# A change to a kernel

A Trainium2 kernel in raw Bass. Each change is traced through the code before it is run; then its result is given, and at the end why.

## The inputs

From the reference program:

~~~python
kernel_name = 'mk_xattn_ffn_d2_seqx_r4_824b05'
~~~

The reference program's inputs, by name, type and shape:

~~~text
x: float32 [16, 100, 256]
ctx_1024: float32 [16, 361, 256]
L0_xattn_Wq: float32 [256, 256]
L0_xattn_bq: float32 [256]
L0_xattn_Wk: float32 [256, 256]
L0_xattn_bk: float32 [256]
L0_xattn_Wv: float32 [256, 256]
L0_xattn_bv: float32 [256]
L0_xattn_Wo: float32 [256, 256]
L0_xattn_bo: float32 [256]
L0_ffn_gate_w: float32 [8, 256]
L0_ffn_expert_bias: float32 [8]
L0_ffn_w_up: float32 [8, 352, 256]
L0_ffn_w_down: float32 [8, 256, 352]
L0_ffn_shared_w_up: float32 [352, 256]
L0_ffn_shared_w_down: float32 [256, 352]
L1_xattn_W_q: float32 [256, 256]
L1_xattn_W_k: float32 [256, 256]
L1_xattn_W_v: float32 [256, 256]
L1_xattn_W_o: float32 [256, 256]
L1_ffn_weight: float32 [256, 256]
L1_ffn_bias: float32 [256]
~~~

## The kernel

This version passes the check below. Parts that the changes do not touch are left out, as marked.

~~~python
import concourse.bass as bass
from concourse import mybir
from contextlib import ExitStack
F32 = mybir.dt.float32
BF16 = mybir.dt.bfloat16
I32 = mybir.dt.int32
ALU = mybir.AluOpType
ACT = mybir.ActivationFunctionType
AX = mybir.AxisListType
BATCH, TOK, KEYS, DM = 16, 100, 361, 256
NH, HD = 16, 16
P = 128
# ... lines 13 to 56 left out
        self.off, self.par = off, off % 2
    def n(self, per_batch, more=0):
        return self.off * per_batch + more
class Step:
    def __init__(self, off):
        self.off = off
    def batch(self, lag):
        b = self.off - lag
        return Batch(b) if 0 <= b < BATCH else None
FIRST_STEP, LAST_STEP = -1, 18
def step_has(off, lag):
    return 0 <= off - lag < BATCH
# ... lines 69 to 94 left out
def attention_ffn_kernel(nc, a, out):
    with ExitStack() as ctx:
# ... lines 97 to 173 left out
        early_loaded, wv0_loaded, late_loaded = sem("early_loaded"), sem("wv0_loaded"), sem("late_loaded")
        zeroed = sem("zeroed")
        x_loaded, ctx_loaded, ctx1_loaded, stored = sem("x_loaded"), sem("ctx_loaded"), sem("ctx1_loaded"), sem("stored")
        moe_staged, moe_cast = sem("moe_staged"), sem("moe_cast")
        wff_loaded, wff_scaled, wff_rounded, wff_binade = sem("wff_loaded"), sem("wff_scaled"), sem("wff_rounded"), sem("wff_binade")
        wff_y, wff_full, wff_ready = sem("wff_y"), sem("wff_full"), sem("wff_ready")
        dve_chain, gp_chain = sem("dve_chain"), sem("gp_chain")
        sp_settled = sem("sp_settled")
        pe_settled, dve_settled, gp_settled = sem("pe_settled"), sem("dve_settled"), sem("gp_settled")
        s0_full, v1_ready, s0_read, nb0_ready = sem("s0_full"), sem("v1_ready"), sem("s0_read"), sem("nb0_ready")
        r_ready, e0_ready, er_ready, w0_ready = sem("r_ready"), sem("e0_ready"), sem("er_ready"), sem("w0_ready")
        s1_full, nb1_ready, e1_ready = sem("s1_full"), sem("nb1_ready"), sem("e1_ready")
        c0_full, c1_full, cx0_ready, cx1_ready = sem("c0_full"), sem("c1_full"), sem("cx0_ready"), sem("cx1_ready")
        c_cleared = sem("c_cleared")
        ct0_ready, ct1_ready, c0_turned, c1_turned = sem("ct0_ready"), sem("ct1_ready"), sem("c0_turned"), sem("c1_turned")
        mv_ready = [sem(f"mv_ready{n}") for n in range(4)]
        xn_ready = [sem(f"xn_ready{n}") for n in range(4)]
        rstd_ready = sem("rstd_ready")
        x1_ready, xb_ready, x3b_ready = sem("x1_ready"), sem("xb_ready"), sem("x3b_ready")
        qb0_ready, qb1_ready, k1_ready = sem("qb0_ready"), sem("qb1_ready"), sem("k1_ready")
        k1_swapped, q1_swapped = sem("k1_swapped"), sem("q1_swapped")
        gates_ready = sem("gates_ready")
        xe0p_ready, xe0_ready, xe1_ready, hs_ready, h_ready = sem("xe0p_ready"), sem("xe0_ready"), sem("xe1_ready"), sem("hs_ready"), sem("h_ready")
        scale_ready, y_ready, binade_ready, xd_ready, x4_ready = sem("scale_ready"), sem("y_ready"), sem("binade_ready"), sem("xd_ready"), sem("x4_ready")
        LAST_AT = 2
        def pt0_of(k):
# ... lines 200 to 211 stand in the diff
            at = TILE_AT.get(TICKS * st.off + k - behind)
            return (at[0], st.off - at[1]) if at else None
        def s1_of(st, k):
            return second(st, k, 0)
        def e1_of(st, k):
            return second(st, k, 1)
        def pt1_of(st, k):
            return second(st, k, 2)
        def alone(b):
            return b.off + 2 >= BATCH
        plan_a, plan_b = [], []
        plan_a += [("k1a", 1), ("v1_0", 1), ("v1_1", 1), ("cx1T", 3), ("k0a", -1), ("xn1T", 1), ("sh_up", 1), ("v0_1", -1), ("q0", -1),
                   ("k0b", -1), ("xeT0", 1)]
        plan_a += [(f"up{x}", 1) for x in range(len(UPS))] + [("xn2T", 1), ("q1", 1)]
        plan_b += [("k1b", 1), ("v0_0", -1), ("cx0T", 1), ("out0", 1), ("v0_2", -1), ("out1", 3), ("gate", 1), ("xn0T", -1), ("v1_2", 1), ("xeT1", 1),
                   ("moe", 1), ("xqT", 3), ("ff", 3)]
        def plan_t(step):
            plan = []
            for k in range(TICKS):
                if pt0_of(k):
                    plan.append((("pt0", pt0_of(k)[0]), pt0_of(k)[1]))
                if pt1_of(step, k):
                    t, lag = pt1_of(step, k)
                    plan.append((("pt1", t, step.off - lag), lag))
            return plan
        A = Bank(sem("bank_a_full"), sem("bank_a_read"), plan_a, ("k0a", "q0", "k0b", "v0_1"))
        B = Bank(sem("bank_b_full"), sem("bank_b_read"), plan_b, ("xn0T", "v0_0", "v0_2"))
        T = Bank(sem("bank_t_full"), sem("bank_t_read"), plan_t)
        def rows_of(t):
            return LAST_ROWS if t == NT - 1 else P
        def quads_of(t):
            done = lambda u: (ROWS if u == NT - 1 else (u + 1) * P) // (PER_Q * TOK)
            return range(done(t - 1) if t else 0, done(t))
# ... lines 245 to 251 stand in the diff
            return NR - 1 if t == NT - 1 else t % (NR - 1)
        def r_of(t):
            return R[turn(t)]
        def nb0_of(t):
            return nb0[0:rows_of(t), turn(t):turn(t) + 1]
        def s1_bank(b, t):
            return S0[0] if alone(b) and alt(b, t) else S1
        def turn_bank(use, b, t):
            return S0[1] if use == "pt1" and alone(b) and alt(b, t) else TB
        def alt(b, t):
            return (b.par + t) % 2
        def ebuf(b, t):
            return (b.par + t // 2) % 2 * 2 + t % 2
        EARLY_SP = [("wk0", W["wk0"]), ("ident", ident)]
        EARLY_ACT = [("wq0", W["wq0"]), ("bk0", bk0), ("groupmask", groupmask), ("bq0", bq0)]
        N_EARLY = len(EARLY_SP) + len(EARLY_ACT)
        LATE = [("wo0", W["wo0"]), ("wq1", W["wq1"]), ("wk1", W["wk1"]), ("wv1", W["wv1"]),
                ("wo1", W["wo1"]), ("bv0", bv0), ("bo0", bo0), ("bff", bff), ("ebias", ebias), ("gate", gate_w),
                ("rope_c", rope_c), ("rope_s", rope_s), ("headmask", headmask)]
        N_LATE = len(LATE) + 3
        N_ZEROED = 1
# ... lines 273 to 279 stand in the diff
        stage_down = PT1[:, :, :].rearrange("p c r -> p (c r)")[:, 0:EH * NHC * DM].rearrange("p (e c n) -> p e c n", e=EH, c=NHC)
        def run_steps(eng, step):
            for j in range(FIRST_STEP, LAST_STEP + 1):
                step(Step(j))
        def on_grid(eng, link, linked, marks, bufs, n, cols, ready, ops):
            y, two_e, w, o = (x[:, :] for x in bufs)
            tt, ts = eng.tensor_tensor, eng.tensor_scalar
            for op in ops:
                if op:
                    linked(marks["grid"])
                if op == 0:
                    ins = ts(w, two_e, ROUND_TO_GRID, 1.0, ALU.mult, ALU.mult)
                if op == 1:
                    ins = tt(o, y, w, ALU.add)
                if op == 2:
                    ins = tt(o, o, w, ALU.subtract)
                if op == 3:
                    ins = tt(w, o, y, ALU.subtract)
                if op == 4:
                    ins = ts(two_e, two_e, 1.0 / 16, 1.0, ALU.mult, ALU.mult)
                if op == 5:
                    ins = tt(w, w, two_e, ALU.subtract)
                if op == 6:
                    ins = ts(w, w, 0.0, 2.0, ALU.is_ge, ALU.mult)
                if op == 7:
                    ins = tt(w, w, two_e, ALU.mult)
# ... lines 306 to 315 left out
        def _(sp):
# ... lines 317 to 323 left out
            def step(st):
                first = st.off
                b = st.batch(-1)
                if b and st.batch(0):
                    A.wait_full(sp, Step(st.off - 1), "v0_1" if b.off == 1 else "k0b")
                    if b.off == 1:
                        B.wait_full(sp, Step(st.off - 1), "v0_2")
                    settle()
                    sp.dma_start(ctxT[:], a["ctxT"][b.off].rearrange("(c p) n -> p c n", p=P)).then_inc(ctx_loaded, 16)
                if st.batch(1):
                    A.wait_read(sp, st, "k1a")
                    settle()
                    B.wait_read(sp, st, "k1b")
# ... lines 337 to 364 left out
                if b and st.batch(1):
                    B.wait_full(sp, st, "v1_2")
# ... lines 367 to 385 left out
            sp.wait_ge(stored, 16 * (BATCH + 1))
        STAGED = [KC * 16, 2 * KC * 16, 2 * KC * 16 + 2 * EH * 16, 2 * KC * 16 + 4 * EH * 16]
        @block.tensor
        def _(pe):
# ... lines 390 to 397 left out
            def scores(ps, QB, K, t):
# ... lines 399 to 401 left out
                elif t == SEAM:
# ... lines 403 to 425 left out
            def transposes(st, use, b, src, n):
                ps = turn_bank(use[0], b, use[1])
                if use[0] == "pt1" and alone(b) and (b.off, use[1]) != (BATCH - 2, 0):
# ... lines 429 to 467 left out
            def weighted0(st, k):
# ... lines 469 to 473 left out
                if b:
                    if QUAD0_OF.get(t) == 0:
                        wait(pe, cx0_ready, b.n(1))
                        if not st.batch(1):
                            B.wait_read(pe, Step(st.off - 1), "v0_0")
                            B.wait_read(pe, Step(st.off - 1), "v0_2")
                            A.wait_read(pe, Step(st.off - 1), "v0_1")
                    T.wait_read(pe, s, ("pt0", t))
                    weighted(b, t, C0, PT0, V0, c0_full, [QUAD0_OF[t]] if t in QUAD0_OF else [], QUADS0)
            def weighted1(st, k):
                for late in (0, 1):
                    at = second(st, k, 3 + late)
                    b = st.batch(at[1]) if at else None
                    if b and alone(b) == bool(late):
                        second_weighted(st, b, at[0])
            def second_weighted(st, b, t):
                if b:
# ... lines 491 to 494 left out
                    if t == 0:
                        if not st.batch(1):
                            A.wait_read(pe, Step(st.off - 1), "v1_0")
                            B.wait_read(pe, Step(st.off - 1), "v1_2")
                    T.wait_read(pe, Step((begins(b.off, t) + 2) // TICKS), ("pt1", t, b.off))
                    weighted(b, t, C1, PT1, V1, c1_full, quads_of(t), [range(q * PER_Q, (q + 1) * PER_Q) for q in range(NQ)])
            def scores1(st, b, t):
# ... lines 502 to 506 left out
                else:
                    wait(pe, e1_ready, b.n(NT, t - 1 if (b.off, t) != (BATCH - 2, 0) else 0))
                    if t == 1:
                        pe.wait_ge(e0_ready, NT * BATCH)
                scores(s1_bank(b, t), QB1, K1[b.par], t).then_inc(s1_full, 1)
            def expert_up(st, u):
# ... lines 513 to 516 left out
                if UPS[u][-1] // NHC >= EH > (UPS[u - 1][-1] // NHC if u else 0):
                    B.wait_read(pe, st, "xeT1")
# ... lines 519 to 531 left out
            def queries0(st, prep):
                B.wait_read(pe, st, "xn0T")
                A.wait_free(pe, st, "q0")
# ... lines 535 to 537 left out
            def first_projections(st, k):
                prep = st.batch(-1)
                if k == 11:
                    pe.wait_ge(early_loaded, 16 * N_EARLY)
                    pe.wait_ge(xn_ready[0], prep.n(1, 1))
                    transposed(B, PB, st, "xn0T", XN[0])
                    pe.wait_ge(ctx_loaded, prep.n(16, 16))
                    keys(A, PA, st, "k0a", "wk0", 0, ctxT).then_inc(A.full, 1)
                if k == 12:
                    queries0(st, prep)
                    pe.wait_ge(wv0_loaded, 16)
                    values(B, PB, st, "v0_0", "wv0", 0, ctxT).then_inc(B.full, 1)
                if k == 27:
                    keys(A, PA, st, "k0b", "wk0", 1, ctxT).then_inc(A.full, 1)
                    values(B, PB, st, "v0_2", "wv0", 2, ctxT).then_inc(B.full, 1)
                    values(A, PA, st, "v0_1", "wv0", 1, ctxT).then_inc(A.full, 1)
            def work(st, k):
                prep, att0, mid, att1, tail = (st.batch(x) for x in (-1, 0, 1, 2, 3))
                if mid:
                    if k == 0:
# ... lines 558 to 560 left out
                        keys(A, PA, st, "k1a", "wk1", 0, ctxT1).then_inc(A.full, 1)
                    if k == 1:
                        keys(B, PB, st, "k1b", "wk1", 1, ctxT1).then_inc(B.full, 1)
# ... lines 564 to 567 left out
                    return
                if prep and k == 5:
                    pe.wait_ge(ctx_loaded, prep.n(16, 16))
                    values(B, PB, st, "v0_0", "wv0", 0, ctxT).then_inc(B.full, 1)
                if mid:
                    if k == 5:
                        values(A, PA, st, "v1_0", "wv1", 0, ctxT1).then_inc(A.full, 1)
                        pe.wait_ge(cx0_ready, mid.n(1, 1))
                        transposed(B, PB, st, "cx0T", CX0[:, :, :].rearrange("p h d -> p (h d)"))
                    if k == 6:
                        B.wait_read(pe, st, "cx0T")
                        B.wait_free(pe, st, "out0")
                        project(lambda c: W["wo0"][:, c, :], lambda c: CXT0[:, c, :], PB[0:TOK, 0:DM]).then_inc(B.full, 1)
                        values(A, PA, st, "v1_1", "wv1", 1, ctxT1).then_inc(A.full, 1)
                    if k == 9:
                        pe.wait_ge(xn_ready[1], mid.n(1, 1))
                        transposed(A, PA, st, "xn1T", XN[1])
                    if k == 10:
                        A.wait_read(pe, st, "xn1T")
                        B.wait_free(pe, st, "gate")
                        project(lambda c: gate_w[:, c, :], lambda c: XNT[1][:, c, :], PB[0:TOK, 0:NE]).then_inc(B.full, 1)
                        A.wait_free(pe, st, "sh_up")
                        for h in range(NHC):
                            last = project(lambda c: XNT[1][:, c, :], lambda c: sw_up[:, c, h * P:(h + 1) * P], PA[:, h * TOK:(h + 1) * TOK])
                        last.then_inc(A.full, 1)
                if prep and k == 7:
# ... lines 594 to 605 stand in the diff
                if prep:
                    if k == 8:
                        keys(A, PA, st, "k0a", "wk0", 0, ctxT).then_inc(A.full, 1)
                    if k == 13:
                        keys(A, PA, st, "k0b", "wk0", 1, ctxT).then_inc(A.full, 1)
                    if k == 11:
                        pe.wait_ge(xn_ready[0], prep.n(1, 1))
                        transposed(B, PB, st, "xn0T", XN[0])
                        values(A, PA, st, "v0_1", "wv0", 1, ctxT).then_inc(A.full, 1)
                    if k == 12:
                        queries0(st, prep)
                if mid:
                    if k in (15, 16):
                        half = k - 15
                        bank, ps = ((A, PA), (B, PB))[half]
                        bank.wait_free(pe, st, f"xeT{half}")
                        pe.wait_ge((xe0_ready, xe1_ready)[half], mid.n(1, 1))
                        if half == 0:
                            pe.wait_ge(xe0p_ready, mid.n(1, 1))
                        o = ps[:, :].bitcast(BF16)
                        for e in range(EH):
                            for c in range(KC):
                                n = e * KC + c
                                last = nc.tensor.transpose(o[:, n * TOK:(n + 1) * TOK], XE[:, half * EH + e, c * P:(c + 1) * P],
                                                           ident16[0:TOK, 0:TOK])
                        last.then_inc(bank.full, 1)
                    if k == 14:
                        values(B, PB, st, "v1_2", "wv1", 2, ctxT1).then_inc(B.full, 1)
                    if k == 17:
                        B.wait_free(pe, st, "moe")
                        pe.wait_ge(hs_ready, mid.n(1, 1))
                        for h, (_, hn) in enumerate(HCH):
                            mm(PB[0:TOK, 0:DM], HS2[0:hn, h, :], sw_down[0:hn, h, :], start=(h == 0), stop=False)
                    for u in DOWNS.get(k, ()):
                        expert_down(st, u)
                if mid:
                    if k == 26:
                        pe.wait_ge(xn_ready[2], mid.n(1, 1))
                        transposed(A, PA, st, "xn2T", XN[2])
                    if k == 27:
                        A.wait_read(pe, st, "xn2T")
                        A.wait_free(pe, st, "q1")
                        for m in range(KC):
# ... lines 649 to 658 stand in the diff
            def step(st):
                prep, att0, mid, att1, tail = (st.batch(x) for x in (-1, 0, 1, 2, 3))
                if st.off == 1:
                    pe.wait_ge(wff_rounded, 1)
                    for kc in range(KC):
                        for m in range(KC):
                            last = nc.tensor.transpose(S1[:, (kc * KC + m) * P:(kc * KC + m + 1) * P],
                                                       WQW[3][:, m * DM + kc * P:m * DM + (kc + 1) * P], ident[:, :])
                    last.then_inc(wff_full, 1)
                if st.off == 2:
                    pe.wait_ge(wff_ready, 1)
                for k in range(TICKS):
                    if k % 4 == 2:
                        if k // 4 == NG - 1:
                            if prep:
                                A.wait_read(pe, st, "k0a" if st.off == FIRST_STEP else "k0b")
                                scores0(prep, (0, 1))
                        elif att0:
                            t = 2 * (k // 4 + 1)
                            scores0(att0, range(t, min(t + 2, NT)))
                    if mid and k == FIRST_UP:
                        expert_up(st, 0)
                    work(st, k)
                    if k % 2 == 0 and k not in (LAST_AT, 4):
                        weighted0(st, k)
                    if mid and FIRST_UP <= k < FIRST_UP + len(UPS) - 1:
                        expert_up(st, k - FIRST_UP + 1)
                    b1 = st.batch(s1_of(st, k)[1]) if s1_of(st, k) else None
                    if b1 and alone(b1):
                        scores1(st, b1, s1_of(st, k)[0])
                    if k % 2 == 0:
                        weighted1(st, k)
                    if pt0_of(k):
                        transposes0(st, k)
                    if pt1_of(st, k) and st.batch(pt1_of(st, k)[1]):
                        t, b = pt1_of(st, k)[0], st.batch(pt1_of(st, k)[1])
                        pe.wait_ge(e1_ready, b.n(NT, t + 1))
                        transposes(st, ("pt1", t, b.off), b, E1[alt(b, t)], rows_of(t))
                    if k % 2 == 1:
                        weighted1(st, k)
                    if k == LAST_AT:
                        weighted0(st, k)
                    if b1 and not alone(b1):
                        scores1(st, b1, s1_of(st, k)[0])
            pe.wait_ge(zeroed, N_ZEROED)
            pe.wait_ge(c_cleared, 1)
            run_steps(pe, step)
        @block.scalar
        def _(act):
            def read(bank, st, use, pairs, func=ACT.Copy):
                bank.wait_full(act, st, use)
                for n, (dst, src, bias) in enumerate(pairs):
                    last = nc.scalar.activation(dst, src, func if bias is None else ACT.Identity, **({} if bias is None else {"bias": bias}))
                last.then_inc(bank.free, 1)
            def read_tokens(bank, ps, st, use, dst, bias=None):
                if bias is None:
                    read(bank, st, use, [(dst[:, :, :], ps[:, 0:KC * TOK].rearrange("p (c n) -> p c n", c=KC), None)])
                else:
                    read(bank, st, use, [(dst[:, c, :], ps[:, c * TOK:(c + 1) * TOK], bias[:, c:c + 1]) for c in range(KC)])
            def read_values(bank, ps, st, use, V, c):
                kn = KCH[c][1]
                read(bank, st, use, [(V[0:kn, c, :, 0:HD], ps[0:kn, 0:DM].rearrange("p (h d) -> p h d", h=NH), None)])
            def read_weights(st, use, b, PT, t):
                n = rows_of(t)
                src = turn_bank(use[0], b, t)[:, 0:KPAD].rearrange("p (c n) -> p c n", c=NKC)[:, :, 0:n]
                dst = PT[:, :, t * P:t * P + n]
                if PT is PT0:
                    if t == NT - 1:
# ... lines 727 to 746 left out
            def first_projections(st, k):
                prep = st.batch(-1)
                if k == 11:
                    read_tokens(B, PB, st, "xn0T", XNT[0])
                    read(A, st, "k0a", [(K0[prep.par][:, 0, :], PA[:, 0:KEYS], bk0[:, 0:1])])
                if k == 12:
                    read_tokens(A, PA, st, "q0", QT, bq0)
                    read_values(B, PB, st, "v0_0", V0[prep.par], 0)
                if k == 27:
                    read(A, st, "k0b", [(K0[prep.par][:, 1, :], PA[:, 0:KEYS], bk0[:, 1:2])])
                    read_values(B, PB, st, "v0_2", V0[prep.par], 2)
                    read_values(A, PA, st, "v0_1", V0[prep.par], 1)
            def work(st, k):
                if st.off == FIRST_STEP:
                    first_projections(st, k)
                    return
                prep, att0, mid, att1, tail = (st.batch(x) for x in (-1, 0, 1, 2, 3))
                hidden = lambda x: PA[:, 0:NHC * TOK].rearrange("p (c n) -> p c n", c=NHC)
                if mid:
                    if k == 0:
                        wait(act, k1_ready, mid.n(KC))
                        read(A, st, "k1a", [(KP[:, 0, :], PA[:, 0:KEYS], None)])
                    if k == 1:
                        read(B, st, "k1b", [(KP[:, 1, :], PB[:, 0:KEYS], None)])
                    if k == 3:
                        act.wait_ge(c0_full, mid.n(1, 1))
                        nc.scalar.activation(CT0[:, :, :].rearrange("p q n -> p (q n)"), C0[:, 0:NQ * TOK], ACT.Copy).then_inc(ct0_ready, 1)
                if prep and k == 5:
                    read_values(B, PB, st, "v0_0", V0[prep.par], 0)
                if mid:
                    if k == 5:
                        read_values(A, PA, st, "v1_0", V1[mid.par], 0)
                        read_tokens(B, PB, st, "cx0T", CXT0, bv0)
                    if k == 6:
                        read_values(A, PA, st, "v1_1", V1[mid.par], 1)
                    if k == 9:
                        read_tokens(A, PA, st, "xn1T", XNT[1])
                    if k == 10:
                        wait(act, gates_ready, mid.n(1))
                        if tail:
                            act.wait_ge(cx1_ready, tail.n(1, 1))
                        B.wait_full(act, st, "gate")
# ... lines 789 to 800 stand in the diff
                        read(A, st, "k0a", [(K0[prep.par][:, 0, :], PA[:, 0:KEYS], bk0[:, 0:1])])
                    if k == 13:
                        read(A, st, "k0b", [(K0[prep.par][:, 1, :], PA[:, 0:KEYS], bk0[:, 1:2])])
                    if k == 11:
                        read_tokens(B, PB, st, "xn0T", XNT[0])
                        read_values(A, PA, st, "v0_1", V0[prep.par], 1)
                    if k == 12:
                        wait(act, qb0_ready, prep.n(KC))
                        read_tokens(A, PA, st, "q0", QT, bq0)
                if mid:
                    if k == FIRST_UP:
                        hidden_units(st, 0)
                    if k in (15, 16):
                        half = k - 15
                        bank, ps = ((A, PA), (B, PB))[half]
                        read(bank, st, f"xeT{half}", [(XET[:, half * EH:(half + 1) * EH, :, :].rearrange("p e c n -> p (e c n)"),
                                                     ps[:, :].bitcast(BF16)[:, 0:EH * KC * TOK], None)])
                    if k == 14:
                        read_values(B, PB, st, "v1_2", V1[mid.par], 2)
                    if k == 13:
                        act.wait_ge(gates_ready, mid.n(1, 1))
                        for e in range(EA):
                            last = nc.scalar.activation(XE[:, e, :], XN[1][:, :], ACT.Copy, scale=gates[:, e:e + 1])
                        last.then_inc(xe0_ready, 1)
                    if FIRST_UP <= k < FIRST_UP + len(UPS) - 1:
                        hidden_units(st, k - FIRST_UP + 1)
                    if k == FIRST_UP + 3:
                        square(st, len(UPS) - 2)
                    if k == FIRST_UP + 4:
                        square(st, len(UPS) - 1)
                if mid:
                    if k == 26:
                        read_tokens(A, PA, st, "xn2T", XNT[2])
# ... lines 834 to 840 stand in the diff
                    act.wait_ge(moe_staged, STAGED[part])
                    es = slice((part % 2) * EH, (part % 2) * EH + EH)
                    if part < 2:
                        for c in range(KC):
                            last = nc.scalar.activation(w_up[:, c, es, 0:HID], stage_up[:, c], ACT.Copy)
                    else:
                        nc.scalar.activation(w_down[:, es, 0:2, :], stage_down[:, :, 0:2, :], ACT.Copy)
                        last = nc.scalar.activation(w_down[0:HCH[2][1], es, 2, :], stage_down[0:HCH[2][1], :, 2, :], ACT.Copy)
                    last.then_inc(moe_cast, 1)
                if st.off == 1 and k == 1:
                    act.wait_ge(wff_full, 1)
                    nc.scalar.activation(w_ff_q[:, :, :], S1[:, 0:KC * DM].rearrange("p (c n) -> p c n", c=KC), ACT.Copy).then_inc(wff_ready, 1)
            def exp_all(b, t):
                n, q = rows_of(t), alt(b, t)
                act.wait_ge(nb0_ready, b.n(NT, t + 1))
                act.wait_ge(s0_read, b.n(NT, t + 1))
                wait(act, w0_ready, b.n(NT, t - 2 if t < 3 else t - 3))
                nc.scalar.activation(E[ebuf(b, t)][0:n, :], S0[q][0:n, 0:KEYS], ACT.Exp, bias=nb0_of(t)).then_inc(e0_ready, 1)
            def step(st):
                prep, att0, mid, att1, tail = (st.batch(x) for x in (-1, 0, 1, 2, 3))
                if st.off == 1:
                    act.wait_ge(late_loaded, 16 * N_LATE)
                for k in range(TICKS):
                    if k == 0 and mid:
                        exp_rest(mid, NT - 1)
                    if k >= 4 and k % 4 < 2 and att0:
                        exp_rest(att0, 2 * (k // 4 - 1) + k % 4)
                    if k % 4 == 1 and att0:
                        for t in range(k // 4 * 2, min(k // 4 * 2 + 2, NT)):
                            exp_all(att0, t)
# ... lines 871 to 890 left out
        @block.vector
        def _(dve):
            chain = [0]
            def link(ins):
                chain[0] += 1
                ins.then_inc(dve_chain, 1)
                return chain[0]
            def linked(n):
                dve.wait_ge(dve_chain, n)
            def settle():
                dve.sem_inc(dve_settled, 1)
            marks = {}
            def layer_stats(x, n):
                marks["s", n] = link(nc.vector.bn_stats(stats[:, n, :], x))
            def layer_mv(n):
                linked(marks["s", n])
                nc.vector.bn_aggr(mv[:, n, :], stats[:, n, :]).then_inc(mv_ready[n], 1)
            def reciprocals(b, C, rec, ready, key):
                dve.wait_ge(ready, b.n(1, 1))
                marks[key] = link(nc.vector.reciprocal(rec[:, :], turned(C)[:, :, HD]))
            def normalise(C, CX, rec, ready, key):
                linked(marks[key])
                nc.vector.tensor_tensor(CX[:, :, :], turned(C)[:, :, 0:HD],
                                        rec[:, :].unsqueeze(2).to_broadcast([TOK, NH, HD]), ALU.mult).then_inc(ready, 1)
            def side(st, h):
# ... lines 916 to 944 stand in the diff
                        dve.wait_ge(scale_ready, tail.n(1, 1))
# ... lines 946 to 956 stand in the diff
                        if h == 40:
                            dve.wait_ge(binade_ready, tail.n(1, 1))
                        joined_grid(h - 40)
                    if h == 54:
                        B.wait_full(dve, st, "ff")
                        dve.wait_ge(x3b_ready, tail.n(1, 1))
                        dve.wait_ge(stored, tail.n(16, 16))
                        nc.vector.tensor_tensor(X4[tail.par][:, :], PB[0:TOK, 0:DM], X3[:, :], ALU.add).then_inc(B.free, 1)
                    if h == 55:
                        B.wait_read(dve, st, "ff")
                        dve.sem_inc(x4_ready, 1)
                if mid:
                    if h == 9:
                        reciprocals(mid, C0, rec0, c0_turned, "r0")
                    if h == 10:
                        normalise(C0, CX0, rec0, cx0_ready, "r0")
                    if h == 13:
                        B.wait_full(dve, st, "out0")
                        dve.wait_ge(xb_ready, mid.n(1, 1))
                        nc.vector.tensor_tensor(X1[:, :], PB[0:TOK, 0:DM], X[mid.par][:, :], ALU.add).then_inc(B.free, 1)
                    if h == 14:
                        B.wait_read(dve, st, "out0")
                        dve.sem_inc(x1_ready, 1)
                        layer_stats(X1[:, :], 1)
                    if h == 15:
# ... lines 982 to 1042 left out
            def gating(st, q):
# ... lines 1044 to 1046 left out
                if q == 45:
                    B.wait_read(dve, st, "gate")
# ... lines 1049 to 1068 left out
            def step(st):
                b = st.batch(0)
                for g in range(NG):
                    tiles = [t for t in (2 * g, 2 * g + 1) if t < NT]
                    for r in range(TOPK_ROUNDS):
                        k = 4 * g + r
                        if b:
                            for t in tiles:
# ... lines 1077 to 1082 left out
                                elif r == 1:
# ... lines 1084 to 1098 left out
                        if b:
                            for t in tiles:
# ... lines 1101 to 1111 left out
                                elif r < TOPK_ROUNDS - 1:
# ... lines 1113 to 1130 left out
        def _(gp):
# ... lines 1132 to 1172 left out
            def step(st):
                prep, att0, mid, att1, tail = (st.batch(x) for x in (-1, 0, 1, 2, 3))
                for k in range(TICKS):
                    if mid and k == 8:
                        layer_norm(mid, X1[:, :], 1, (xe1_ready, mid.n(1)))
                    if k % 4 == 0 and att0:
                        for t in range(k // 4 * 2, min(k // 4 * 2 + 2, NT)):
                            n, q = rows_of(t), alt(att0, t)
                            gp.wait_ge(v1_ready, att0.n(NT, t + 1))
                            wait(gp, er_ready, att0.n(NT, t - 3))
# ... lines 1183 to 1186 left out
                    if k >= 4 and k % 4 < 2 and att0:
# ... lines 1188 to 1192 left out
                        difference(att0, t, st)
                    if mid:
# ... lines 1195 to 1197 left out
                        if k == 11:
                            A.wait_read(gp, st, "sh_up")
# ... lines 1200 to 1202 left out
                        if k == 13:
                            gp.wait_ge(gates_ready, mid.n(1, 1))
                            settle()
                            for half, experts in ((0, range(EA, EH)), (1, range(EH, NE))):
                                for e in experts:
                                    last = nc.gpsimd.tensor_scalar(XE[:, e, :], XN[1][:, :], gates[:, e:e + 1], 1.0, ALU.mult, ALU.mult)
                                last.then_inc((xe0p_ready, xe1_ready)[half], 1)
                        if k == 25:
                            wait(gp, s1_full, mid.n(NT, -NT))
                            linked(marks["k"])
                            for h in range(KC):
                                nc.gpsimd.tensor_tensor(K1[mid.par][:, h, :], KP[:, h, :], KS[:, h, :], ALU.add).then_inc(k1_ready, 1)
                        if k == 24:
                            layer_norm(mid, X2[mid.par][:, :], 2)
                    if att1:
                        if k == 1:
                            gp.wait_ge(q1_swapped, att1.n(32, 32))
                            c = rope_c[:, 0:TOK].unsqueeze(1).to_broadcast([P, KC, TOK])
                            s = rope_s[:, 0:TOK].unsqueeze(1).to_broadcast([P, KC, TOK])
                            link(nc.gpsimd.tensor_tensor(QR[:, 0], QR[:, 0], c, ALU.mult))
                            linked(link(nc.gpsimd.tensor_tensor(QR[:, 1], QR[:, 1], s, ALU.mult)))
                            marks["q"] = link(nc.gpsimd.tensor_tensor(QR[:, 0], QR[:, 0], QR[:, 1], ALU.add))
                        if k in (2, 3):
                            h = k - 2
                            wait(gp, s1_full, att1.n(NT, 0 if h else SEAM + 1 - NT))
                            linked(marks["q"])
# ... lines 1229 to 1247 stand in the diff
                            on_grid(nc.gpsimd, link, linked, marks, QW, TOK, DM, xd_ready, GRID[k])
                    if prep:
                        if k == 9:
                            layer_norm(prep, X[prep.par][:, :], 0)
                        if st.off == FIRST_STEP and k == 14:
                            gp.wait_ge(early_loaded, 16 * N_EARLY)
                            nc.gpsimd.tensor_copy(ident16[:, :], ident[:, :])
                        if k in (14, 23):
                            h = (k - 14) // 9
                            A.wait_read(gp, st, "q0")
                            if att0:
                                gp.wait_ge(s0_full, att0.n(NT, (HALF, NT)[h]))
                            if h:
                                for c in range(KC):
                                    rest_rows(c, QT[:, c, :])
                            by_group(h, QT[:, h, :]).then_inc(qb0_ready, 1)
                    if att0 and k == 15:
                        if st.off == 0:
                            gp.wait_ge(late_loaded, 16 * N_LATE)
                        gp.wait_ge(xn_ready[0], att0.n(1, 1))
                        nc.gpsimd.tensor_tensor(X[att0.par][:, :], X[att0.par][:, :], bo0[:, :], ALU.add).then_inc(xb_ready, 1)
                    if st.off == 0:
                        if k == 2:
                            gp.wait_ge(wff_scaled, 1)
                            scaled(WQW[0], P, KC * DM, WQW[0][:, :], wff_y)
                        if k == 5:
# ... lines 1274 to 1306 left out
def kernel(**inputs):
# ... lines 1308 to 1314 left out
    data = {
# ... lines 1316 to 1318 left out
        "gate": g["L0_ffn_gate_w"].T, "ebias": np.broadcast_to(g["L0_ffn_expert_bias"][None], (TOK, NE)),
# ... lines 1320 to 1331 left out
    out = nc.dram_tensor("out", (BATCH, TOK, DM), F32, kind="ExternalOutput").ap()
# ... lines 1333 to 1335 left out
~~~

## The check

Each version is built for the chip and then run in the instruction-level simulator with its race detector on. The run must end, and the outputs must be finite and agree with the reference within bounds. A version can fail by a data race, a semaphore race, a deadlock, NaN or inf, wrong values, a read of memory that it has not written, or a refusal by the build. The simulator fills memory that was never written with NaN and refuses most reads of bytes that still belong to an earlier tile. The race detector takes semaphore waits and drains, with what follows from them, as order. Queue order serves between TensorE's matmuls and transposes, except in the row-tile case below; on another engine it does not order a compute instruction's write after an earlier compute instruction's read, whatever the distance. It also counts as data races, when nothing orders them, two engines on one PSUM bank and 32-partition quadrant, reads included; two matmuls from different row tiles of one tiling mode into one bank and quadrant; and two Pool instructions in which different Q7 cores both read or both write the same 16 partitions, the cores being counted from each operand's start partition. A wait on an engine's compute instruction covers its earlier compute instructions. Most reads of SBUF or PSUM bytes last written under another tensor's name are refused, padding included.

## Change 1, to the kernel above

~~~diff
--- before.py
+++ after.py
@@ -200,12 +200,15 @@
             if k == LAST_AT:
                 return (NT - 1, 1)
             return (k // 2 - 2, 0) if k % 2 and k > 3 else None
+        GAP_AT = 6
         LATER = {6: 2, 7: 4, 8: 4, 9: 4, 10: 4, 11: 4, 12: 4}
         def begins(b, t):
             if b == BATCH - 2:
                 later = LATER.get(t, 0)
+            elif b == BATCH - 1:
+                later = 2
             else:
-                later = 2 if b == BATCH - 1 else 0
+                later = 2 if t >= GAP_AT else 0
             return TICKS * (b + 2) + SECOND + 2 * t + later
         TILE_AT = {begins(b, t): (t, b) for b in range(BATCH) for t in range(NT)}
         def second(st, k, behind):
@@ -245,7 +248,7 @@
         def place_of(t):
             return 2 * (t // HALF) + t % 2, t % HALF // 2
         def tail_shift(st):
-            return 4 if st.off > BATCH else 0
+            return 2 if st.off > BATCH else 0
         def turned(C):
             return C[0:TOK, 0:NQ * P].rearrange("p (h d) -> p h d", h=NH)
         def turn(t):
@@ -273,7 +276,7 @@
         MOE_STAGES = 4
         CASTS = [(0, 6), (0, 14), (0, 22), (1, 6)]
         EH, EA = NE // 2, 2
-        GRID = {17: range(0, 3), 18: range(3, 5), 19: range(5, 7), 21: range(7, 10)}
+        GRID = {18: range(0, 3), 19: range(3, 5), 20: range(5, 7), 22: range(7, 10)}
         FIRST_UP = 16
         DOWNS = {18: (0,), 19: (1,), 20: (2,), 21: (3, 4)}
         stage_up = PT1[:, :, :].rearrange("p c r -> p (c r)")[:, 0:KC * EH * HID].rearrange("p (c e h) -> p c e h", c=KC, e=EH)
@@ -594,12 +597,12 @@
                     values(B, PB, st, "v0_2", "wv0", 2, ctxT).then_inc(B.full, 1)
                 if tail:
                     d = tail_shift(st)
-                    if k == 5 + d:
+                    if k == 7 + d:
                         turn_back(tail, C1, CT1, ct1_ready, c1_turned)
-                    if k == 7 + d:
+                    if k == 9 + d:
                         pe.wait_ge(cx1_ready, tail.n(1, 1))
                         transposed(A, PA, st, "cx1T", CX1[:, :, :].rearrange("p h d -> p (h d)"))
-                    if k == 8 + d:
+                    if k == 10 + d:
                         A.wait_read(pe, st, "cx1T")
                         B.wait_free(pe, st, "out1")
                         project(lambda c: W["wo1"][:, c, :], lambda c: CXT1[:, c, :], PB[0:TOK, 0:DM]).then_inc(B.full, 1)
@@ -649,10 +652,10 @@
                             last = project(lambda c: XNT[2][:, c, :], lambda c: W["wq1"][:, c, m * P:(m + 1) * P], PA[:, m * TOK:(m + 1) * TOK])
                         last.then_inc(A.full, 1)
                 if tail:
-                    if k == 24:
+                    if k == 25:
                         pe.wait_ge(xd_ready, tail.n(1, 1))
                         transposed(B, PB, st, "xqT", QW[3])
-                    if k == 25:
+                    if k == 26:
                         B.wait_read(pe, st, "xqT")
                         B.wait_free(pe, st, "ff")
                         project(lambda c: w_ff_q[:, c, :], lambda c: XNT[3][:, c, :], PB[0:TOK, 0:DM]).then_inc(B.full, 1)
@@ -789,12 +792,12 @@
                         nc.scalar.activation(gexp, PB[0:TOK, 0:NE], ACT.Exp, scale=-1.0).then_inc(B.free, 1)
                         wait(act, hs_ready, mid.n(1))
                         read(A, st, "sh_up", [(HS[:, :, :], hidden(0), None)], ACT.Relu)
-                if tail and k == 4 + tail_shift(st):
+                if tail and k == 6 + tail_shift(st):
                     act.wait_ge(c1_full, tail.n(1, 1))
                     nc.scalar.activation(CT1[:, :, :].rearrange("p q n -> p (q n)"), C1[:, 0:NQ * TOK], ACT.Copy).then_inc(ct1_ready, 1)
                 if prep and k == 7:
                     read_values(B, PB, st, "v0_2", V0[prep.par], 2)
-                if tail and k == 7 + tail_shift(st):
+                if tail and k == 9 + tail_shift(st):
                     read_tokens(A, PA, st, "cx1T", CXT1)
                 if prep:
                     if k == 8:
@@ -834,7 +837,7 @@
                     if k == 27:
                         wait(act, qb1_ready, mid.n(KC))
                         read(A, st, "q1", [(QR[:, 0, :, :].rearrange("p c n -> p (c n)"), PA[:, 0:KC * TOK], None)])
-                if tail and k == 24:
+                if tail and k == 25:
                     read_tokens(B, PB, st, "xqT", XNT[3])
                 if (st.off, k) in CASTS:
                     part = CASTS.index((st.off, k))
@@ -916,29 +919,29 @@
                 prep, att0, mid, att1, tail = (st.batch(x) for x in (-1, 0, 1, 2, 3))
                 if tail:
                     d = 2 * tail_shift(st)
-                    if h == 12 + d:
+                    if h == 16 + d:
                         reciprocals(tail, C1, rec1, c1_turned, "r1")
-                    if h == 13 + d:
+                    if h == 17 + d:
                         normalise(C1, CX1, rec1, cx1_ready, "r1")
-                    if h == 17 + d:
+                    if h == 21 + d:
                         B.wait_full(dve, st, "out1")
                         nc.vector.tensor_tensor(X3[:, :], PB[0:TOK, 0:DM], X2[tail.par][:, :], ALU.add).then_inc(B.free, 1)
-                    if h == 18 + d:
+                    if h == 22 + d:
                         B.wait_read(dve, st, "out1")
                         layer_stats(X3[:, :], 3)
-                    if h == 19 + d:
+                    if h == 23 + d:
                         layer_mv(3)
-                    if h == 20 + d and st.off == LAST_STEP:
+                    if h == 24 + d and st.off == LAST_STEP:
                         dve.wait_ge(rstd_ready, 1)
                         nc.vector.tensor_scalar(XN[3][:, :], X3[:, :], mv[:, 3, 0:1], rstd[:, 3:4], ALU.subtract, ALU.mult).then_inc(xn_ready[3], 1)
-                    if h == 25 + d:
+                    if h == 28 + d:
                         dve.wait_ge(xn_ready[3], tail.n(1, 1))
                         marks["q"] = link(nc.vector.tensor_reduce(qs[0:TOK, 0, 0:NB], XN[3][:, :].rearrange("p (b k) -> p b k", k=BLK),
                                                                   AX.X, ALU.max, apply_absolute_value=True))
-                    if h == 26 + d:
+                    if h == 29 + d:
                         linked(marks["q"])
                         marks["q"] = link(nc.vector.tensor_scalar(qs[0:TOK, 1, 0:NB], qs[0:TOK, 0, 0:NB], 1.0 / FP6_MAX, 1e-30, ALU.mult, ALU.max))
-                    if h == 27 + d:
+                    if h == 30 + d:
                         linked(marks["q"])
                         nc.vector.reciprocal(qs[0:TOK, 2, 0:NB], qs[0:TOK, 1, 0:NB]).then_inc(scale_ready, 1)
                     if h == 35 and st.off == LAST_STEP:
@@ -946,11 +949,11 @@
                         inv = qs[0:TOK, 2, 0:NB].unsqueeze(2).to_broadcast([TOK, NB, BLK])
                         nc.vector.tensor_tensor(QW[0][:, :].rearrange("p (b k) -> p b k", k=BLK), XN[3][:, :].rearrange("p (b k) -> p b k", k=BLK),
                                                 inv, ALU.mult).then_inc(y_ready, 1)
-                    if h == 32 + d // 2:
+                    if h == 33 + d // 2:
                         dve.wait_ge(y_ready, tail.n(1, 1))
                         marks["q"] = link(nc.vector.tensor_scalar(QW[1][:, :].bitcast(I32), QW[0][:, :].bitcast(I32),
                                                                   0x7F800000, None, ALU.bitwise_and))
-                    if h == 34 + d // 2:
+                    if h == 35 + d // 2:
                         linked(marks["q"])
                         nc.vector.tensor_scalar(QW[1][:, :], QW[1][:, :], 1.0, None, ALU.max).then_inc(binade_ready, 1)
                     if 40 <= h < 47 and not att0:
@@ -1229,19 +1232,19 @@
                             by_head(QB1, h, QR[:, 0, h, :], qb1_ready)
                     if tail:
                         d = tail_shift(st)
-                        if k == 10 + d and st.off == LAST_STEP:
+                        if k == 12 + d and st.off == LAST_STEP:
                             gp.wait_ge(mv_ready[3], tail.n(1, 1))
                             linked(link(nc.gpsimd.tensor_scalar(rstd[:, 3:4], mv[:, 3, 1:2], 1e-5, None, ALU.add)))
                             nc.gpsimd.tensor_tensor(rstd[:, 3:4], rstd[:, 3:4], minus_half[0:TOK, :], ALU.pow).then_inc(rstd_ready, 1)
-                        if k == 10 + d and st.off != LAST_STEP:
+                        if k == 12 + d and st.off != LAST_STEP:
                             layer_norm(tail, X3[:, :], 3)
-                        if k == 14 + d and st.off != LAST_STEP:
+                        if k == 15 + d and st.off != LAST_STEP:
                             gp.wait_ge(scale_ready, tail.n(1, 1))
                             scaled(QW[0], TOK, DM, XN[3][:, :], y_ready)
-                        if k == 15 + d:
+                        if k == 16 + d:
                             gp.wait_ge(xn_ready[3], tail.n(1, 1))
                             nc.gpsimd.tensor_tensor(X3[:, :], X3[:, :], bff[:, :], ALU.add).then_inc(x3b_ready, 1)
-                        if k == 17 and att0:
+                        if k == 18 and att0:
                             gp.wait_ge(binade_ready, tail.n(1, 1))
                             settle()
                         if k in GRID and att0:
~~~

### Trace

1. Hunks in order.
 - `begins`: ordinary batches get `later = 2` only from `t >= GAP_AT`, which moves the second attention's tiles (S1, E1, PT1, C1).
 - `tail_shift`: 4 becomes 2 for `st.off > BATCH`.
 - `GRID`: each Pool key one tick later (QW buffers).
 - PE tail: `turn_back` moves from 5+d to 7+d, `cx1T` (bank A) from 7+d to 9+d, `out1` (bank B) from 8+d to 10+d.
 - PE `xqT` and `ff` (bank B): 24, 25 become 25, 26.
 - ACT: CT1 copy 4+d to 6+d, `cx1T` read 7+d to 9+d, `xqT` read 24 to 25.
 - DVE `side`: r1 reciprocals and normalise, `out1` read, layer stats, scale and binade move by 1 to 4 half ticks.
 - Pool: layer norm, `scaled`, the bff add and the `settle` move by 1 or 2 ticks.
 - `plan_a`, `plan_b` and the Bank constructors are in no hunk.

2. Does the new `begins` collide in `TILE_AT`? TOK is 100 and NH 16, so 1600 rows in tiles of 128 give NT = 13, the last holding 64 rows. That gives seven groups of two tiles; `k = 4 * g + r` and `k // 4 == NG - 1` are consistent with TICKS = 28. For an ordinary batch the offsets are 0, 2, ..., 10, then 14, ..., 26. The next batch starts at 28, so no key repeats. Batch 14 uses LATER: 0..10, 14, 18, ..., 28; batch 15 has offsets 2..26, which are 30..54 on batch 14's scale. The keys are distinct. `plan_t` is computed from `pt0_of` and `pt1_of`, so bank T's plan follows the new times by itself.

3. How do banks A and B learn the order of their uses? `plan_a` and `plan_b` are literal lists of (use, lag), passed to `Bank(sem("bank_a_full"), sem("bank_a_read"), plan_a, ...)`. Each bank has one full semaphore and one free semaphore, raised with `.then_inc(A.full, 1)` and `last.then_inc(bank.free, 1)`. A wait that names a use, such as `A.wait_free(pe, st, "q0")`, must turn it into a count, and after the first step the plan is the only printed order it has. The class body stands in left-out lines 69 to 94, so the exact arithmetic is unseen.
 The old issue order supports that reading. PE issues on A: k1a at 0, v1_0 at 5, v1_1 at 6, cx1T at 7, k0a at 8, xn1T at 9, sh_up at 10, v0_1 at 11, q0 at 12, k0b at 13, xeT0 at 15. That is `plan_a` entry by entry.

4. Does bank A's new issue order still match? The first step with a tail is off = 3 (lag 3, batch 0). There prep is batch 4 and mid is batch 2, and `tail_shift` is 0 because 3 is not above 16. The plan for this step begins k1a, v1_0, v1_1, cx1T, k0a, xn1T.
 PE now issues k1a at k = 0, v1_0 at 5, v1_1 at 6, then k0a under `if k == 8: keys(A, PA, st, "k0a", ...)`. At k = 9 the `if mid` block issues xn1T, and only after it the tail block reaches `if k == 9 + d` and cx1T. So k0a and xn1T both precede cx1T in program order, while the plan puts cx1T first.

5. What happens at k0a? Let F be the uses of A before step 3. The plan gives k1a F+1, v1_0 F+2, v1_1 F+3, cx1T F+4, k0a F+5. Before overwriting PA, k0a needs the use before it in the plan to be read: free at F+4. Only F+3 reads can have happened, since the fourth is ACT's `read_tokens(A, PA, st, "cx1T", CXT1)`, which needs cx1T's matmul. PE issues that at k = 9, behind the k0a wait on its own in-order stream. PE waits on itself through ACT. The body of `keys` is left out, but it receives the bank, the step and the use.

6. Could ACT free it anyway? On ACT `read(A, st, "k0a", ...)` at k = 8 starts with `bank.wait_full(act, st, use)`, so full must reach F+5. With v1_1 done it stands at F+3. ACT's cx1T read is now at k = 9, later in ACT's own stream. Even if k0a were issued on PE without its wait, full would be F+4 and ACT would not pass until PE issued another use. No other printed instruction raises A.free for cx1T. The cycle stays closed.

7. Does bank B show the same thing? `plan_b` has out0, v0_2, `("out1", 3)`, gate. At k = 10 the `if mid` block runs `B.wait_free(pe, st, "gate")` and the gate projection before the tail block's `if k == 10 + d` with out1. The gate wait counts out1's read by DVE, which needs out1 from PE, again later in the same stream. A second cycle, independent of the first, would be met at k = 10 of the same step.

8. Do the late steps escape? At off = 17 and 18 prep and mid are absent, so cx1T and out1 have no such neighbours. At off = 16 mid is batch 15 and d = 0, so xn1T precedes cx1T there too. The fault runs from off = 3 through 16, and step 3 meets it first.

9. Remaining moves, briefly. PE `xqT` and `ff` at 25 and 26 stay in plan order after moe. The ACT copy of CT1 at 6 precedes `turn_back` at 7, which precedes DVE's reciprocals at h = 16. GRID at 18 to 22 follows the `settle` at 18, which is printed before `if k in GRID`. These hold no fault that would come before step 3, k = 8.

10. Could it end as a race instead? A wait that never passes lets no later access run, so nothing unordered follows from it. Values cannot be wrong before the stop either: step 3 is never finished on PE, and `sp.wait_ge(stored, 16 * (BATCH + 1))` cannot be met. The Trainium skill's debugging page names an unsatisfiable set of semaphore waits among the usual causes of a kernel hang, and that is this shape.

11. Weighing: the certain fault, given counts taken from the plan, is bank A at off = 3, k = 8, with bank B's gate behind it at k = 10. The Bank class and the body of `keys` are unseen, but the agreement of the old issue order with the lists leaves little room. The forecast is a deadlock: PE waits for a read of cx1T that it has not yet issued.

Verdict before the run: it deadlocks (chance of passing: 4 in 100).

### Result

The version failed with a data race.

~~~text
RaceCondition: Single-core race (core 0)
WRITE(V1_0) without proper synchronization with prior op READ(V1_0) which is PE instruction #733, but this WRITE is only synchronized with PE instructions through #727.
Prior Instruction I-1573 :  PE Matmult wait:S[bank_t_read]>=52 out=[dt.float32@C1_set+300:[[512, 17], [1, 100]]] in=[dt.float32@PT1_set+1200:[[4800, 128], [1, 100]], dt.float32@V1_0_set+204:[[816, 128], [1, 17]]] start_tensor_calc=True stop_tensor_calc=False tile_size=(128, 32) tile_position=(0, 0) 
Current Instruction I-9741 : ACT Activation wait:S[bank_a_full]>=44 out=[dt.float32@V1_0_set:[[816, 128], [17, 16], [1, 16]]] in=[dt.float32@PA_set:[[512, 128], [1, 256]], 0, 1, 0] func=ActivationFunctionType.Copy  update:S[bank_a_read]++1
~~~

## Trying a fix

ACT's copy for `v1_0` writes `V1_0` at `bank_a_full>=44`, which covers PE only through #727, while PE #733 still reads it for head 12. `wait:S[bank_t_read]>=52` counts 39 first-attention and 13 second-attention reads, so #733 is tile 12 of batch 0, in step 3. `later = 2 if t >= GAP_AT else 0` moved that tile's weighting from tick 3 to 5, where `weighted1` follows `work`. PE issues `v1_0` of batch 2, same parity, in `work` at tick 5: too early now. Its issue must follow the weighting; tick 6 supplies that by PE order, whereas an ACT wait on `c1_full` could block reads in left-out lines. Trace steps 4 to 7 found a second fault behind this one: `plan_a` and `plan_b` must list the new issue order of `cx1T` and `out1`.

~~~diff
--- before.py
+++ after.py
@@ -224,8 +224,8 @@
             return b.off + 2 >= BATCH
         plan_a, plan_b = [], []
-        plan_a += [("k1a", 1), ("v1_0", 1), ("v1_1", 1), ("cx1T", 3), ("k0a", -1), ("xn1T", 1), ("sh_up", 1), ("v0_1", -1), ("q0", -1),
+        plan_a += [("k1a", 1), ("v1_0", 1), ("v1_1", 1), ("k0a", -1), ("xn1T", 1), ("cx1T", 3), ("sh_up", 1), ("v0_1", -1), ("q0", -1),
                    ("k0b", -1), ("xeT0", 1)]
         plan_a += [(f"up{x}", 1) for x in range(len(UPS))] + [("xn2T", 1), ("q1", 1)]
-        plan_b += [("k1b", 1), ("v0_0", -1), ("cx0T", 1), ("out0", 1), ("v0_2", -1), ("out1", 3), ("gate", 1), ("xn0T", -1), ("v1_2", 1), ("xeT1", 1),
+        plan_b += [("k1b", 1), ("v0_0", -1), ("cx0T", 1), ("out0", 1), ("v0_2", -1), ("gate", 1), ("out1", 3), ("xn0T", -1), ("v1_2", 1), ("xeT1", 1),
                    ("moe", 1), ("xqT", 3), ("ff", 3)]
         def plan_t(step):
@@ -575,8 +575,8 @@
                 if mid:
                     if k == 5:
-                        values(A, PA, st, "v1_0", "wv1", 0, ctxT1).then_inc(A.full, 1)
                         pe.wait_ge(cx0_ready, mid.n(1, 1))
                         transposed(B, PB, st, "cx0T", CX0[:, :, :].rearrange("p h d -> p (h d)"))
                     if k == 6:
+                        values(A, PA, st, "v1_0", "wv1", 0, ctxT1).then_inc(A.full, 1)
                         B.wait_read(pe, st, "cx0T")
                         B.wait_free(pe, st, "out0")
@@ -779,7 +779,7 @@
                 if mid:
                     if k == 5:
-                        read_values(A, PA, st, "v1_0", V1[mid.par], 0)
                         read_tokens(B, PB, st, "cx0T", CXT0, bv0)
                     if k == 6:
+                        read_values(A, PA, st, "v1_0", V1[mid.par], 0)
                         read_values(A, PA, st, "v1_1", V1[mid.par], 1)
                     if k == 9:
~~~

With `v1_0` issued at tick 6, the full count that ACT awaits stands behind the weighting of tick 5, and `v1_1` follows it in both streams as planned. The plans now match PE: `k0a`, `xn1T`, `cx1T`, `sh_up` on bank A and `v0_2`, `gate`, `out1`, `xn0T` on bank B, and the readers keep that order. The remaining risk is a left-out wait that leaned on the former order of `out1` and `gate`, or another buffer freed too early by the late tiles. A pass is more likely than not. Chance of passing: 75 in 100.

The patched version passed the check.

The pass bears out that ACT's write of `v1_0` into `V1` had to be ordered after the last weighting; the patched version was not run on a chip. The try's sentence that the issue must follow the weighting is stricter than the rule: only the write must, and a wait of ACT on the weighting would order it too. The patch cures the race by queue order with no new wait, keeps every shift of the change, and gives up issuing and reading `v1_0` at tick 5. The two plan edits were not run alone, so neither is proven necessary. Ticks "3 to 5" rest on `SECOND` in left-out lines and are likely, not printed.

## Why change 1 failed

A wait on a PE compute instruction's increment covers that instruction and earlier PE compute ones, never a later reader of the buffer about to be written. The rule comes from the check's terms. Before the change, the last tile's weighting stood ahead of `values(A, PA, st, "v1_0", ...)` on PE, so the bank's full count covered it without any wait of its own.

The second fault, which no run showed and which rests on the left-out `Bank` class, has its own rule: a bank whose waits are counted from a plan needs the uses issued in the plan's order. Otherwise PE can wait for a read of a use that it issues only later.

A chip would be exposed to the race too: the Trainium skill's overview calls unsynchronised access by independent engines a real hazard, and batch 0 could be multiplied by batch 2's values.

The trace in hindsight. Step 2 stops short. It tested the new `begins` only for colliding keys and for bank T's plan, and did not ask whether the shifted matmuls kept their place among the other PE work. No step visited V1. Setting `if k % 2 == 1: weighted1(st, k)`, printed after `work(st, k)`, against the `v1_0` issue at `k == 5` and the parity of `V1[mid.par]` would have shown it. The CT1 copy's move from `4 + tail_shift(st)` to 6 hinted that the last tile now ends around k = 5.

Step 9 clears only the moves it lists, and `begins` is not among them. Step 10's dismissal of a race, with its claim that values cannot be wrong before the stop, is false: k = 5 comes first, in the very step 3 that the trace chose. Step 11's forecast of a deadlock therefore names the wrong failure.

The plan mismatch of steps 4 to 7 is likely a second, later fault: the race stopped the run before it, and the patched version, which puts `cx1T` after `xn1T` and `out1` after `gate`, never meets it.

To carry over. When a schedule change delays the last readers of a reused buffer, check on the reader's queue that they still stand before the compute instruction whose semaphore releases the next write, or give that write a wait on them; a wait on that instruction covers only it and earlier compute ones.
